# A change to a kernel

A Trainium2 kernel in raw Bass. Each change is traced through the code before it is run; then its result is given, and at the end why.

## The inputs

From the reference program:

~~~python
kernel_name = 'mk_macaron_d2_jaxref_r8_7416b0'
~~~

The reference program's inputs, by name, type and shape:

~~~text
L0_attn_x: float32 [4, 1024, 128]
L0_attn_Wq: float32 [128, 128]
L0_attn_bq: float32 [128]
L0_attn_Wk: float32 [128, 128]
L0_attn_bk: float32 [128]
L0_attn_Wv: float32 [128, 128]
L0_attn_bv: float32 [128]
L0_attn_Wo: float32 [128, 128]
L0_attn_bo: float32 [128]
L0_attn_projection: float32 [16, 32, 8]
L0_ffn_expert_sel: float32 [32, 128]
L0_ffn_keys: float32 [32, 128, 64]
L0_ffn_values: float32 [32, 64, 128]
L1_attn_P_q: float32 [16, 128, 64]
L1_attn_P_k: float32 [16, 128, 64]
L1_attn_P_v: float32 [16, 128, 64]
L1_attn_P_o: float32 [16, 128, 64]
L1_ffn_Wg: float32 [128, 8]
L1_ffn_W1: float32 [8, 128, 512]
L1_ffn_b1: float32 [8, 512]
L1_ffn_W2: float32 [8, 512, 128]
L1_ffn_b2: float32 [8, 128]
~~~

## The kernel

This version passes the check below. Parts that the changes do not touch are left out, as marked.

~~~python
from contextlib import ExitStack
from dataclasses import dataclass
from typing import Callable
import concourse.bass as bass
from concourse import mybir
F32 = mybir.dt.float32
F32R = mybir.dt.float32r
BF16 = mybir.dt.bfloat16
I32 = mybir.dt.int32
U32 = mybir.dt.uint32
ALU = mybir.AluOpType
ACT = mybir.ActivationFunctionType
AX = mybir.AxisListType
P = 128
BATCH, SEQ = 4, 1024
T = BATCH * SEQ
NT = T // P
BT = 4
BLK = BT * P
# ... lines 20 to 26 left out
KVW = HPC * HD0
# ... lines 28 to 34 left out
QT = SEQ // P
LOGIT_SCALE = 8.0
MASKED = 1e38
# ... lines 38 to 73 left out
def build(nc, I, out):
    top = ExitStack()
    def sb(name, shape, dt, stack=top):
        return stack.enter_context(nc.sbuf_tensor(name, shape, dt))
# ... lines 78 to 82 left out
        held.append(nc.alloc_semaphore(name))
        return held[-1]
    x = sb("x", [P, NT, P], F32)
    xh = sb("xh", [P, T], F32R)
    xl = sb("xl", [P, T], F32R)
    w32_mem = ExitStack()
    w32 = sb("w32", [P, 4, 2048], F32, w32_mem)
    w32_mem.close()
    wreg = sb("wreg", [P, 4, 2048], F32R)
    r = sb("r", [P, 2, BLK], F32)
    hg = sb("hg", [P, 2, BLK], F32)
    raw_mem = ExitStack()
    raw_all = sb("raw_all", [P, 4, H1 * DK], F32, raw_mem)
    raw_q, raw_k, raw_v, raw_o = (raw_all[:, k, :] for k in range(4))
    raw_mem.close()
    raw_flat = raw_all[:].rearrange("p a n -> p (a n)")
    HID = 5
    hidden = raw_flat[:, 0:HID * BLK].rearrange("p (s n) -> p s n", n=BLK)
    row_even = raw_flat[:, 4 * H1 * DK - 2 * BT * ROW:].rearrange("p (t c w) -> p t c w", t=BT, c=2)
    hh = sb("hh", [P, SLOTS, BLK], F32R)
    hl = sb("hl", [P, SLOTS, BLK], F32R)
    later_mem = ExitStack()
    later = sb("later", [P, T], F32, later_mem)
    later_mem.close()
    spare_sets_room = sb("spare_sets_room", [P, T], F32R)
    gate = sb("gate", [P, NT, 32], F32)
# ... lines 109 to 115 stand in the diff
    wg_centred = sb("wg_centred", [P, E1], F32)
    ln_eps = sb("ln_eps", [P, 1], F32)
    b1c = sb("b1c", [P, NF1], F32)
    b2c = sb("b2c", [P, E1], F32)
    kept_nb, kept_rs = sb("kept_nb", [P, NT], F32), sb("kept_rs", [P, NT], F32)
    weight2 = sb("weight2", [P, 2, NT], F32)
    answer = sb("answer", [P, 2, NT], I32)
    expert_of = sb("expert_of", [P, SPARSE + 2], I32)
    blank = sb("blank", [P, ROW], F32)
    row = sb("row", [P, BT, 2, ROW], F32)
    b1_now, b2_now = sb("b1_now", [P, 2, F1 // P], F32), sb("b2_now", [P, 2], F32)
    answer_to = sb("answer_to", [P, 2, BT], I32)
    rows = nc.dram_tensor("rows", [ROWS, ROW], F32, kind="Internal").ap()
    answers = nc.dram_tensor("answers", [2 * T, P], F32, kind="Internal").ap()
    st = sb("st", [P, BT, 6], F32)
    mv = sb("mv", [P, BT, 2], F32)
    var, rs, rt = (sb(n, [P, BT], F32) for n in ("var", "rs", "rt"))
    ed = sb("ed", [P, 2, BT, P], F32)
    xn = ed[:, 0]
    oT = ed[:, 1].rearrange("p t d -> p (t d)")
    psum = top.enter_context(nc.psum_tensor("psum", [P, 8, BLK], F32))
    def bank(k):
        return psum[:, k, :]
    def tiles(k):
        return psum[:, k, :].rearrange("p (t d) -> p t d", t=BT)
    def blk(i, n=BLK):
        return bass.ds(i * n, n)
    def spread_gates(pe, dst, i):
        for t in range(BT):
            one = gate[:, bass.ds(i * BT + t, 1), :].rearrange("p a e -> p (a e)")
            for c in range(P // E0):
                last = pe.matmul(dst[c * E0:(c + 1) * E0, t * P:(t + 1) * P], one, ident[:], start=True, stop=True)
# ... lines 148 to 197 left out
    def deviations(dve, then, some=slice(0, NT)):
# ... lines 199 to 222 left out
    def split_pe(pe, S, beside=None):
        for i in range(NB):
# ... lines 225 to 227 left out
            for t in range(BT):
                last = pe.transpose(tiles(i % 2)[:, t, :], ed[:, i % 2, t, :], ident[:])
# ... lines 230 to 280 left out
    def setup():
# ... lines 282 to 289 left out
        S = {n: sem("op_" + n) for n in names}
# ... lines 291 to 293 left out
        B_X, B_L, B_P, B_M, B_W, B_V = (0, 1), (2, 3), 4, 5, 6, 7
# ... lines 295 to 313 left out
            sp.dma_start(rawB1[:], I["L1_ffn_b1"].rearrange("e (q p) -> (e q) p", p=P)).then_inc(w_load, 16)
            sp.dma_start(rawB2[:], I["L1_ffn_b2"]).then_inc(w_load, 16)
            for k, n in enumerate("qkv"):
                sp.dma_start(rawA[:, k, :], I["L0_attn_W" + n]).then_inc(w_load, 16)
                sp.dma_start(bcol[:, k:k + 1], I["L0_attn_b" + n].rearrange("(p a) -> p a", a=1)).then_inc(w_load, 16)
            for k, n in enumerate("kv"):
                sp.dma_start(kv_bias[:, k * P:(k + 1) * P], I["L0_attn_b" + n].rearrange("(a p) -> a p", a=1).to_broadcast([P, P])
                             ).then_inc(w_load, 16)
            sp.dma_start(wo0[:], I["L0_attn_Wo"]).then_inc(w_load, 16)
            sp.dma_start(bo_all[:], I["L0_attn_bo"].rearrange("(a p) -> a p", a=1).to_broadcast([P, P])).then_inc(w_load, 16)
        def gpsimd(pool):
            n = 0
            def then(ins):
                nonlocal n
                n += 1
                ins.then_inc(fixed, 1)
                pool.wait_ge(fixed, n)
            def select(m, pattern, base, cm, op, fill):
                then(pool.affine_select(out=m, in_=m, compare_op=op, fill=fill, base=base,
                                        pattern=pattern, channel_multiplier=cm))
            then(pool.memset(ident[:], 0.0))
            select(ident[:], [[-1, P]], 0, 1, ALU.not_equal, 1.0)
            pool.memset(mean_of[:], 1.0 / P)
            pool.memset(ln_eps[:], LN_EPS)
            pool.memset(spare_p[:], 0.0).then_inc(consts, 1)
            then(pool.memset(before[:], 1.0))
# ... lines 340 to 346 stand in the diff
            select(pair_ones[:, H1 + 1:H1 + 2], [[0, 1]], -DK, 1, ALU.is_ge, 0.0)
            pool.iota(iota[:], [[1, 32]], base=0, channel_multiplier=0,
                      allow_small_or_imprecise_dtypes=True)
            pool.iota(iota8[:], [[1, E1]], base=-E1, channel_multiplier=0,
                      allow_small_or_imprecise_dtypes=True)
            pool.iota(answer[:], [[T, 2], [P, NT]], base=0, channel_multiplier=1)
            then(pool.memset(blank[:], 0.0))
            pool.memset(blank[:, P:], NOWHERE)
            then(pool.memset(headones[:], 1.0))
            v = headones[:].rearrange("p (g d) -> p g d", d=HD0)
            select(v, [[-HD0, H0], [0, HD0]], 0, 1, ALU.is_ge, 0.0)
            select(v, [[HD0, H0], [0, HD0]], HD0 - 1, -1, ALU.is_ge, 0.0)
            then(pool.memset(m32[:], 1.0))
            v = m32[:].rearrange("p (g d) -> p g d", d=HD0)
            select(v, [[-FEAT0, HPC], [0, HD0]], 0, 1, ALU.is_ge, 0.0)
            select(v, [[FEAT0, HPC], [0, HD0]], FEAT0 - 1, -1, ALU.is_ge, 0.0)
            then(pool.memset(ones32[:], 1.0))
            pool.wait_ge(p_load, 16)
            for c in range(NCH):
                then(pool.tensor_copy(bigP[:, c], rawP[:, c:c + 1, :].to_broadcast([P, H0, HD0])))
                select(bigP[:, c], [[-FEAT0, H0], [0, HD0]], FEAT0 * HPC * c, 1, ALU.is_ge, 0.0)
                select(bigP[:, c], [[FEAT0, H0], [0, HD0]], FEAT0 - 1 - FEAT0 * HPC * c, -1, ALU.is_ge, 0.0)
            pool.tensor_copy(iota[0:1, 0:1], iota[0:1, 0:1]).then_inc(consts, 1)
            def low(i):
                pool.wait_ge(S["xT_out"], i + 1)
                pool.wait_ge(S["xh_done"], i + 1)
                pool.tensor_tensor(xl[:, blk(i)], xT[:, blk(i)], xh[:, blk(i)].bitcast(F32), ALU.subtract)
            def rest_of(k, part, parts):
                hi, lo, w = weights[k]
                pool.wait_ge(cast, k + 1)
                step = w.shape[1] // parts
# ... lines 378 to 390 left out
        def tensor(pe):
            def turn(i):
                pe.wait_ge(S["xn_ready"], i + 1)
                wait_past(pe, S["xh_done"], i - 1)
                for t in range(BT):
                    last = pe.transpose(tiles(B_X[i % 2])[:, t, :], ed[:, i % 2, t, :], ident[:])
# ... lines 397 to 404 left out
            def small_ones():
# ... lines 406 to 408 left out
                for c in range(NCH):
                    last = pe.transpose(tiles(B_P)[:, c, :], bigP[:, c].rearrange("p h d -> p (h d)"), ident[:])
                last.then_inc(wp_done, 1)
                for k, n in enumerate((1, 0)):
                    last = pe.transpose(bank(B_W)[:, k * P:(k + 1) * P], rawA[:, n, :], ident[:])
                last.then_inc(wp_done, 1)
                pe.transpose(bank(B_M)[:, 0:NF1], rawB1[:], ident[0:NF1, 0:NF1])
                pe.transpose(bank(B_M)[:, NF1:NF1 + E1], rawB2[:], ident[0:E1, 0:E1])
# ... lines 417 to 430 left out
            pe.transpose(bank(B_P)[:, 0:E0], rawS[:], ident[0:E0, 0:E0]).then_inc(s_turned, 1)
# ... lines 432 to 442 left out
        def scalar(act):
# ... lines 444 to 460 left out
            def round_weights(k, load, count):
                hi, lo, w = weights[k]
                act.wait_ge(load, 16 * count)
# ... lines 464 to 472 left out
            def fold(k):
                act.wait_ge(folded, k + 1)
                if k < 2:
                    src = bank((B_V, B_W)[k])
                    act.activation(raw_fold[:, k, :], src, ACT.Copy).then_inc(fold_raw, 1)
                    act.activation((wkp, wqp)[k][:, 0], src, ACT.Copy).then_inc(fold_out, 1)
                elif k == 2:
                    act.activation(neg_bp[:], bank(B_P), ACT.Copy, scale=-1.0)
                    for c in range(NCH):
                        mine = slice(c * KVW, (c + 1) * KVW)
                        act.activation(bp_rows[mine, :], bank(B_P)[mine, c * P:(c + 1) * P], ACT.Copy)
                        act.activation(mask4[mine, :], headones[mine, :].rearrange("p (h d) -> p h d", d=HD0)
# ... lines 485 to 515 left out
            def then(ins):
                nonlocal n
                n += 1
                ins.then_inc(S["step"], 1)
                dve.wait_ge(S["step"], n)
# ... lines 521 to 554 left out
    def wait_past(e, semaphore, count):
        if not isinstance(count, int) or count > 0:
            e.wait_ge(semaphore, count)
# ... lines 558 to 561 left out
    def choose_gates(dve, k, S, gtok, left, parts=(0, 1, 2)):
# ... lines 563 to 577 left out
            dve.tensor_tensor(gate[:, blk(k, BT), :], gtok[:, :, 0:E0], left[:, :, 0:E0], ALU.subtract).then_inc(S["gate_set"], 1)
# ... lines 579 to 597 left out
    adj, both, sums, s1, s2 = (later[:, 8 * N + a:8 * N + a + w] for a, w in ((0, 2 * E1), (16, 2 * E1), (32, 2 * NT), (96, NT),
                                                                             (128, NT)))
# ... lines 600 to 603 left out
    def choose_step(dve, i, k, S, found):
# ... lines 605 to 617 left out
        def wide(v):
            return v[:].unsqueeze(2).to_broadcast([P, BT, E1])
        raw = found[:, RAW_AT:RAW_AT + BT * E1].rearrange("p (t e) -> p t e", t=BT)
        below = L[:, four, :]
        back8 = iota8[:].unsqueeze(1).to_broadcast([P, BT, E1])
        m1, m2 = (m16[:, c * E1:(c + 1) * E1, four].rearrange("p e t -> p t e") for c in range(2))
        before_e, behind_e = (run[:].rearrange("p (e k) -> p e k", e=E1 + 1)[:, a:a + E1, 0] for a in range(2))
        if k == 0:
            last = dve.tensor_reduce(most[:], raw, AX.X, ALU.max)
        elif k == 1:
            last = dve.tensor_tensor(below, raw, wide(most), ALU.subtract)
        elif k == 2:
            last = dve.scalar_tensor_tensor(eq[:], below, 0.0, back8, ALU.is_equal, ALU.mult)
        elif k in (3, 9):
            last = dve.tensor_reduce(top_at[:], eq[:], AX.X, ALU.min)
        elif k in (4, 10):
            last = dve.tensor_tensor(m1 if k == 4 else m2, back8, wide(top_at), ALU.is_equal)
        elif k == 5:
            last = dve.scalar_tensor_tensor(rest[:], m1, -3e38, below, ALU.mult, ALU.add)
        elif k == 6:
            last = dve.tensor_reduce(most[:], rest[:], AX.X, ALU.max)
        elif k == 7:
            last = dve.tensor_tensor(eq[:], rest[:], wide(most), ALU.is_equal)
# ... lines 641 to 650 left out
        elif k == 14:
            last = dve.tensor_tensor(place[:], place[:], shift[:].unsqueeze(2).to_broadcast([P, E1, 2 * BT]), ALU.add)
# ... lines 653 to 655 left out
        elif k == 16:
            last = dve.tensor_reduce(row_sum[:], place[:].rearrange("p e (c t) -> p c t e", c=2), AX.X, ALU.add)
# ... lines 658 to 671 left out
        at = i * BT + t
        last = act.activation(row_of(i)[:, t, :, 0:P], x[:, at:at + 1, :].to_broadcast([P, 2, P]), ACT.Identity,
                              bias=kept_nb[:, at:at + 1], scale=kept_rs[:, at:at + 1])
        last.then_inc(S["filled"], 1)
    def tag_rows(dve, i, S):
        wait_sent(dve, S, i)
        dve.tensor_copy(row_of(i)[:, :, :, P:].bitcast(I32), answer[:, :, blk(i, BT)].rearrange("p c t -> p t c").unsqueeze(3)
# ... lines 679 to 696 left out
    def experts(dve, S):
        n = 0
        def then(ins):
            nonlocal n
            n += 1
            ins.then_inc(S["end_step"], 1)
            dve.wait_ge(S["end_step"], n)
# ... lines 704 to 710 left out
        then(dve.tensor_tensor(near, shifted.unsqueeze(2).to_broadcast([P, 32, E1]),
                               last_of.unsqueeze(1).to_broadcast([P, 32, E1]), ALU.is_ge))
        then(dve.tensor_reduce(found, near, AX.X, ALU.add))
        then(dve.tensor_tensor(near, near, blocks.unsqueeze(1).to_broadcast([P, 32, E1]), ALU.mult))
        then(dve.tensor_reduce(first_of, near, AX.X, ALU.add))
# ... lines 716 to 724 left out
        def then(ins):
            nonlocal n
            n += 1
            ins.then_inc(S["pos_step"], 1)
            dve.wait_ge(S["pos_step"], n)
# ... lines 730 to 737 left out
    def answer_weights(dve, S):
        n = 0
        def then(ins):
            nonlocal n
            n += 1
            ins.then_inc(S["weight_step"], 1)
            dve.wait_ge(S["weight_step"], n)
        def wide(v):
            return v.unsqueeze(2).to_broadcast([P, NT, E1])
        M1, M2 = (m16[:, k * E1:(k + 1) * E1, :].rearrange("p e t -> p t e") for k in range(2))
        then(dve.tensor_tensor(pos2, pos2, adj[:].unsqueeze(2).to_broadcast([P, 2 * E1, NT]), ALU.add))
        then(dve.tensor_reduce(s1, G, AX.X, ALU.add))
        then(dve.reciprocal(s2, s1))
        then(dve.tensor_tensor(G, G, wide(s2), ALU.mult))
        then(dve.tensor_tensor(A, M1, M2, ALU.add))
        then(dve.tensor_tensor(A, A, G, ALU.mult))
        then(dve.tensor_reduce(s1, A, AX.X, ALU.add))
        then(dve.tensor_scalar(s1, s1, GATE_EPS, None, ALU.add))
        then(dve.reciprocal(s2, s1))
        then(dve.tensor_tensor(G, G, wide(s2), ALU.mult))
# ... lines 758 to 760 left out
        then(dve.tensor_reduce(sums, tmp.rearrange("p c e t -> p c t e"), AX.X, ALU.add))
        dve.tensor_scalar(weight2[:], sums, 0.5, None, ALU.mult).then_inc(S["weighted"], 1)
    def blank_rows(sp, blanked):
        with sp.Fori(0, ROWS // BLK) as k:
            sp.dma_start(rows[blk(k), :].rearrange("(t p) w -> p t w", p=P),
                         blank[:].unsqueeze(1).to_broadcast([P, BT, ROW])).then_inc(blanked, 16)
        sp.wait_ge(blanked, 16 * (ROWS // BLK))
    PAIRS = H1 // 2
# ... lines 769 to 781 left out
    def heads_pe(pe, H):
        pe.wait_ge(H["o_dealt"], 1)
        for k in range(2):
            for q in range(BT):
                last = pe.transpose(tiles(B_O[k])[:, q, :], dealt_o[:, (k * BT + q) * P:(k * BT + q + 1) * P], ident[:])
# ... lines 787 to 831 left out
    def gated(ph, ahead, choose_late, nf, up, dn, scale):
        names = ["up_done", "g_done", "g_copied", "hg_done", "hi_done", "lo_dve", "lo_pool", "dn_done", "oT_ready",
                 "back_done", "added", "xn_ready", "xT_done", "xh_done", "xl_done", "step", "blanked"]
        S = {n: sem(f"{ph}_{n}") for n in names}
# ... lines 836 to 864 left out
        def next_xT(pe, i):
            pe.wait_ge(S["xn_ready"], i + 1)
            wait_past(pe, S["xl_done"], i)
            for t in range(BT):
                last = pe.transpose(tiles(B_XT)[:, t, :], xn[:, t, :], ident[:])
# ... lines 870 to 898 left out
        def tensor(pe):
# ... lines 900 to 927 left out
            def back(i, first):
# ... lines 929 to 931 left out
                for t in range(BT):
                    last = pe.transpose(tiles(B_BACK)[:, t, :], oT[:, t * P:(t + 1) * P], ident[:])
# ... lines 934 to 1033 left out
    def sort_sems(ph, first):
        names = ("up_done", "g_done", "g_copied", "hid_done", "dn_done", "oT_ready", "back_done", "added", "step", "root", "scaled",
                 "xT_done", "xT_copied", "logit_done", "r_init", "pick_step", "place_step", "counted", "filled", "tagged", "spaced", "all_counted",
                 "end_step", "logits_scaled", "pos_step", "listed", "sorted", "exp_done")
        if first:
            names += ("routed", "gate_in", "cleared", "max_done", "top_set", "rest_set", "gate_set")
        S = {n: sem(f"{ph}_{n}") for n in names}
        S["sent"] = [sem(f"{ph}_sent{a}") for a in range(2)]
        return S
    def first_gates(S):
# ... lines 1044 to 1049 left out
        def squash(act, src):
            act.wait_ge(S["routed"], 1)
            act.activation(gtok[:, :, 0:E0], src[:, 0:P].rearrange("p (t e) -> p t e", t=BT), ACT.Sigmoid).then_inc(S["gate_in"], 1)
# ... lines 1053 to 1059 left out
        def copy(act, src):
            act.wait_ge(S["g_done"], 1)
            act.activation(hg[:, 1, :], src, ACT.Copy).then_inc(S["g_copied"], 1)
        return Gates(S, route, squash, choose, spread, copy)
    def sorted_ffn(S, nf, up, dn, relu, scale, first=False, ahead=None, closing=None, weights=None, used=()):
# ... lines 1065 to 1092 left out
        def tensor(pe):
# ... lines 1094 to 1122 left out
            def back(k):
# ... lines 1124 to 1127 left out
                for t in range(BT):
                    last = pe.transpose(tiles(B_TURN)[:, t, :], oT[:, t * P:(t + 1) * P], ident[:])
                last.then_inc(S["back_done"], 1)
            def turn_x(k):
                pe.wait_ge(S["added"], k + 1)
                for t in range(BT):
                    last = pe.transpose(tiles(B_TURN)[:, t, :], x[:, k * BT + t, :], ident[:])
# ... lines 1135 to 1143 left out
            def count(k):
# ... lines 1145 to 1150 left out
            for i in range(PERIODS):
                for j in range(nf):
# ... lines 1153 to 1164 left out
                    for k in last_apart(i, j, COUNT, LAST_COUNT):
                        count(k)
# ... lines 1167 to 1177 left out
        def scalar(act):
# ... lines 1179 to 1225 left out
            act.activation(G, L, ACT.Exp).then_inc(S["exp_done"], 1)
        def vector(dve):
# ... lines 1228 to 1280 left out
            dve.tensor_tensor(L, L, kept_rs[:].unsqueeze(2).to_broadcast([P, NT, E1]), ALU.mult).then_inc(S["logits_scaled"], 1)
            positions(dve, S)
        def gpsimd(pool):
# ... lines 1284 to 1289 left out
            for k in range(NB):
# ... lines 1291 to 1293 left out
                if k == 0:
                    for one in used:
                        pool.sem_clear(one)
# ... lines 1297 to 1306 left out
    UNROLL = SEQ // BLK
# ... lines 1308 to 1349 left out
    def linear_kv(ahead, late):
        names = ("kv_done", "f_done", "biased", "squared", "reduced", "rooted", "n_set", "inv", "spread", "scaled", "f_ready", "cleared",
                 "sums_done", "fin_step", "y_ready", "turned", "kept", "summed", "ks_read", "w_load")
        S = {n: sem(f"a0_{n}") for n in names}
# ... lines 1354 to 1366 left out
        def turn(pe, b):
            pe.wait_ge(S["y_ready"], b + 1)
            wait_past(pe, S["ks_read"], b)
            for k in range(2):
                last = pe.transpose(bank(B_T)[:, k * P:(k + 1) * P], y_sums[:, k * P:(k + 1) * P], ident[:])
# ... lines 1372 to 1377 left out
        def tensor(pe):
# ... lines 1379 to 1383 left out
            def keys_values(i):
                wait_past(pe, S["biased"], 2 * i)
                pe.wait_ge(ahead["xl_done"], i + 1)
                for t in range(BT):
                    half = t % 2 * 2 * P
                    token_major(bank(B_KV[t // 2])[:, half:half + 2 * P], KVT, i * BT + t).then_inc(S["kv_done"], 1)
# ... lines 1390 to 1393 left out
            def sums(i):
# ... lines 1395 to 1403 left out
                for t in range(BT):
                    for k in range(2):
                        for c in range(NCH):
                            if k == 0:
                                mine = v_scaled[:, i % 2, t * P + c * KVW:t * P + (c + 1) * KVW]
                            else:
                                mine = k_inv[i % 2][:, t, c, :]
                            last = pe.matmul(bank(B_X[b % 2])[c * KVW:(c + 1) * KVW, k * KVN:(k + 1) * KVN], mine,
                                             feat_k[i % 2][:, t, c, :], start=(u == 0 and t == 0 and k == 0),
                                             stop=(u == UNROLL - 1 and t == BT - 1), skip_group_check=True)
# ... lines 1414 to 1438 left out
        def gpsimd(pool):
# ... lines 1440 to 1443 left out
            for i in range(NB):
# ... lines 1445 to 1449 left out
                pool.tensor_tensor(xb, xb, bo_all[:].unsqueeze(1).to_broadcast([P, BT, P]), ALU.add)
        def scalar(act):
            for i in range(NB):
# ... lines 1453 to 1460 left out
                act.activation(k_inv[i % 2].rearrange("p t c (h d) -> p (t c h) d", d=HD0),
                               rn[:].unsqueeze(2).to_broadcast([P, BT * H0, HD0]), ACT.Copy).then_inc(S["spread"], 1)
                if i == 1:
                    late.scalar(act)
        def keep(dve, b):
            dve.wait_ge(S["turned"], b + 1)
            dve.tensor_tensor(kvbd[:, b].rearrange("p k (c w) -> p (k c) w", c=NCH),
                              bank(B_T)[:, 0:2 * P].rearrange("p (g w) -> p g w", w=KVW),
                              m32[:].unsqueeze(1).to_broadcast([P, 2 * NCH, KVW]), ALU.mult).then_inc(S["kept"], 1)
# ... lines 1470 to 1484 left out
        def vector(dve):
            def bias(i, a):
# ... lines 1487 to 1489 left out
                dve.tensor_tensor(kv_raw[:, :, 2 * a:2 * a + 2, :], bank(B_KV[a]).rearrange("p (t k n) -> p k t n", t=2, k=2),
                                  kv_bias[:].rearrange("p (k n) -> p k n", k=2).unsqueeze(2).to_broadcast([P, 2, 2, P]), ALU.add
# ... lines 1492 to 1498 left out
            def norms(i, n):
                if n == 0:
                    dve.wait_ge(S["squared"], i + 1)
                    wait_past(dve, S["rooted"], i)
                    dve.tensor_reduce(k_sum[:], k_sq.rearrange("p (g d) -> p g d", d=HD0), AX.X, ALU.add
# ... lines 1504 to 1513 left out
            def then(ins):
                nonlocal n
                n += 1
                ins.then_inc(S["fin_step"], 1)
                dve.wait_ge(S["fin_step"], n)
            def finish(b):
# ... lines 1520 to 1524 left out
                then(dve.tensor_reduce(v_sum[:], own_four[:], AX.X, ALU.add))
# ... lines 1526 to 1530 left out
                dve.tensor_scalar(y_sums[:, P:], y_sums[:, P:], YAT_EPS * SEQ, None, ALU.add).then_inc(S["y_ready"], 1)
# ... lines 1532 to 1575 left out
    def linear_q(ahead, end_pe, end_dve, gates):
        names = ("q_done", "squared", "nn_done", "rooted", "n_set", "s_done", "relu_done", "num_done", "den_done", "num_set", "den_step",
                 "den_set", "d_turned", "inv", "wide", "w_turned", "o_ready", "y_done", "added", "step", "root", "scaled", "xn_ready",
                 "xT_done", "xT_out", "xl_done")
        S = {n: sem(f"a0q_{n}") for n in names}
# ... lines 1581 to 1584 left out
        def turn_wide(pe, i):
            pe.wait_ge(S["wide"], i + 1)
            for t in range(BT):
                last = pe.transpose(tiles(B_T)[:, t, :], r_wide[:, t * P:(t + 1) * P], ident[:])
# ... lines 1589 to 1597 left out
        def next_xT(pe, i):
            pe.wait_ge(S["xn_ready"], BT * (i + 1))
            wait_past(pe, S["xT_out"], i)
            for t in range(BT):
                last = pe.transpose(tiles(B_XT)[:, t, :], xn[:, t, :], ident[:])
            last.then_inc(S["xT_done"], 1)
        def tensor(pe):
# ... lines 1605 to 1615 left out
            def attend(i, k):
# ... lines 1617 to 1621 left out
                for c in range(NCH):
                    mine = slice(c * KVW, (c + 1) * KVW)
                    last = pe.matmul(bank((B_NUM, B_DEN)[k])[mine, :], kvbd[:, i // UNROLL, k, mine], feat_q[i % 2][:, c, :],
                                     start=True, stop=True)
                last.then_inc(S["den_done" if k else "num_done"], 1)
            def turn_den(i):
# ... lines 1628 to 1633 left out
                for t in range(BT):
                    last = pe.transpose(tiles(B_T)[:, t, :], q_den[:, t * P:(t + 1) * P], ident[:])
# ... lines 1636 to 1672 left out
        def widen(act, i):
            act.wait_ge(S["inv"], i + 1)
            wait_past(act, S["w_turned"], i)
            act.activation(r_wide.rearrange("p (g d) -> p g d", d=HD0), rn[:].unsqueeze(2).to_broadcast([P, BT * H0, HD0]),
                           ACT.Copy).then_inc(S["wide"], 1)
# ... lines 1678 to 1746 left out
        def inverse(dve, i):
            dve.wait_ge(S["d_turned"], i + 1)
            wait_past(dve, S["wide"], i)
# ... lines 1750 to 1841 left out
        S = {n: sem(f"{ph}_{n}") for n in names}
# ... lines 1843 to 1845 left out
    def moe_experts(S, before):
# ... lines 1847 to 1857 left out
        class Block:
            def __init__(self, g, c, loop):
                self.g, self.c, self.loop = g, c, loop
                self.n, self.odd, self.half = 2 * g + c, c % 2, g + c // 2
# ... lines 1862 to 1867 left out
        def iterations(e, one):
            for c in (-1, 0, 1):
                one(Block(0, c, False))
            with e.Fori(1, (SPARSE - 1) // 2) as g:
                for a in range(2):
                    one(Block(g, a, True))
            for c in range(SPARSE - 1, SPARSE + 2):
                one(Block(0, c, False))
        def sync(sp):
# ... lines 1877 to 1879 left out
            def one(b):
# ... lines 1881 to 1885 left out
                if back.there():
                    if back.past(2):
                        sp.wait_ge(y_sent[back.odd], 16 * BT * back.half)
                    sp.dma_start(answer_to[:, back.odd, :].unsqueeze(2), rows_from(sp, back)[:, :, P:].bitcast(I32),
# ... lines 1890 to 1893 left out
            iterations(sp, one)
        def tensor(pe):
            def turn(b):
                pe.wait_ge(x_load[b.odd], 16 * (b.half + 1))
                if b.past(1):
                    pe.wait_ge(S["xl_done"], b.n)
                for t in range(BT):
                    last = pe.transpose(tiles(B_XT)[:, t, :], x_in[:, b.odd, t, :], ident[:])
# ... lines 1902 to 1925 left out
            def back(b):
# ... lines 1927 to 1929 left out
                for t in range(BT):
                    last = pe.transpose(tiles(B_BACK)[:, t, :], yT[:, t * P:(t + 1) * P], ident[:])
                last.then_inc(S["back_done"], 1)
            def one(b):
# ... lines 1934 to 1943 left out
            iterations(pe, one)
        def scalar(act):
# ... lines 1946 to 1972 left out
            def one(b):
# ... lines 1974 to 1985 left out
            iterations(act, one)
        def vector(dve):
# ... lines 1988 to 2018 left out
            def leave(b):
                dve.wait_ge(S["back_done"], b.n + 1)
                if b.past(2):
                    dve.wait_ge(y_sent[b.odd], 16 * BT * b.half)
                dve.tensor_copy(y_row[:, b.odd], tiles(B_BACK)).then_inc(S["y_out"], 1)
            def one(b):
# ... lines 2025 to 2053 left out
            iterations(dve, one)
            dve.wait_ge(before["exp_done"], 1)
            answer_weights(dve, S)
        def gpsimd(pool):
            def one(b):
                out = b + -2
                if out.there():
                    pool.wait_ge(S["y_out"], out.n + 1)
                    pool.wait_ge(to_load[out.odd], 16 * (out.half + 1))
# ... lines 2063 to 2072 left out
            for c in range(SPARSE + 2):
                one(Block(0, c, False))
        return Stage(S, tensor, scalar, vector, gpsimd, sync)
    def moe_combine(before, S, beside=None):
# ... lines 2077 to 2238 left out
        def tensor(pe):
            if final:
                return
            for i in range(NB):
                if i == 2 * PAIR + 1:
                    beside.next(pe)
                if i in by_act:
                    pe.wait_ge(S["xn_act"], by_act.index(i) + 1)
                else:
                    pe.wait_ge(S["xn_dve"], by_dve.index(i) + 1)
                if i == 2 * PAIR:
                    beside.out(pe)
                for t in range(BT):
                    last = pe.transpose(tiles(B_XT[i])[:, t, :], normal[:, i * BT + t, :], ident[:])
# ... lines 2253 to 2256 left out
    def softmax_diagonal(split, used):
        names = ("projected", "out_act", "out_dve", "k_hi", "k_lo", "q_hi", "q_lo", "multiplied", "scored", "mx_done", "diag_in",
                 "exp_done", "own_turned", "arg_set", "all_exp", "inverted", "p_set", "p_kept", "blanked")
        S = {n: sem(f"a1_{n}") for n in names}
        sets = [w[:].rearrange("p s n -> p (s n)")[:, k * SEQ:(k + 1) * SEQ] for w in (hh, hl) for k in range(2)]
        spare_sets = [spare_sets_room[:, k * SEQ:(k + 1) * SEQ] for k in range(4)]
        KH, KL, QH, QL = zip(sets, spare_sets)
        KF = (r[:].rearrange("p s n -> p (s n)"), row[:].rearrange("p s c w -> p (s c w)")[:, 0:SEQ])
# ... lines 2265 to 2267 left out
        arg, esum = gate[:, :, 0:H1], gate[:, :, H1:]
        PER = BATCH
        UNITS = PAIRS * PER
        BANKS = 8
        PROJECT = (("q", 1), ("k", 1), ("k", 0), ("q", 0))
        NP = len(PROJECT)
        ORDER = (1, 5, 6, 4, 2, 3, 7)
        LITTLE = {1: (1,), 2: (2, 0), 3: (3,)}
        DIAG, QUARTERS = 1, 4
# ... lines 2277 to 2281 left out
            return NP + u * PER_UNIT
        def project_bank(v, k):
            return (k if v == 0 else before_unit(v - 1) + k) % BANKS
        def first_bank(u, n):
            at = before_unit(u) + (NP if u < UNITS - 1 else 0) + sum(BANKS_OF[:n])
            return at % BANKS
        def scored_before(u, n, a):
            return u * NS + 2 * n + a
        def wide(q):
            return (q + 1) * P
        def big_scores(u, n, a):
            k = first_bank(u, n) + 2 * a
            return psum[:, k % BANKS:k % BANKS + 2, 0:wide(ORDER[n]) // 2]
        def small_scores(u, n, q, a):
            at = 3 * P if q == 0 else 0
            return psum[:, (first_bank(u, n) + a) % BANKS, at:at + wide(q)]
        def kept_at(w, u, q, a):
            g, b = which(u)
            return w[:, b * QT + q:b * QT + q + 1, 2 * g + a:2 * g + a + 1].rearrange("p t a -> p (t a)")
        def spare_of(u, a):
            return psum[:, (first_bank(u, ORDER.index(DIAG)) + a) % BANKS, 2 * P:]
        def which(u):
            return u % PAIRS, u // PAIRS
        def turned_own(src):
            return src.rearrange("p (k c e) -> p c k e", k=2, c=QUARTERS)[:, :, :, 0:H1]
        last_user = {}
# ... lines 2308 to 2320 stand in the diff
            e.wait_ge(S["projected"], v * NP + k + 1)
            wait_past(e, S["multiplied"], v - 1 if kind == "k" else v)
        def gpsimd(pool):
            def split(v):
                s = v % 2
                wait_out(pool, v, "k")
                if v >= 2:
                    pool.wait_ge(S["scored"], (v - 1) * NS)
                pool.tensor_copy(KH[s], KF[s]).then_inc(S["k_hi"], 1)
                pool.wait_ge(S["k_hi"], v + 1)
                pool.tensor_tensor(KL[s], KF[s], KH[s].bitcast(F32), ALU.subtract).then_inc(S["k_lo"], 1)
                wait_out(pool, v, "q")
                pool.tensor_copy(QH[s], QF).then_inc(S["q_hi"], 1)
                pool.wait_ge(S["q_hi"], v + 1)
                pool.tensor_tensor(QL[s], QF, QH[s].bitcast(F32), ALU.subtract).then_inc(S["q_lo"], 1)
                wait_past(pool, S["scored"], v and scored_before(v - 1, ORDER.index(DIAG), 1) + 1)
                pool.tensor_tensor(prod, QF, KF[s], ALU.mult).then_inc(S["multiplied"], 1)
            split(0)
            for u in range(1, UNITS):
                split(u)
                if u == UNITS // 2:
                    pool.wait_ge(S["blanked"], 16 * (ROWS // BLK))
                    for one in used:
                        pool.sem_clear(one)
        def sync(sp):
            blank_rows(sp, S["blanked"])
        def open_pe(pe):
            for k in range(NP):
                project(pe, 0, k)
        def next_pe(pe):
# ... lines 2351 to 2358 stand in the diff
            copy_out_dve(dve, 0)
        def turn_own(pe, b, dst):
            pe.wait_ge(S["diag_in"], (b + 1) * PAIRS)
            for k in range(2):
                last = pe.transpose(dst[:, k * P:(k + 1) * P], own[:, b % 2, k * P:(k + 1) * P], ident[:])
            return last
        def project(pe, v, k):
            kind, half = PROJECT[k]
            g, b = which(v)
            wh, wl = (all_w[:, 2 * (kind == "k") + w, g * P:(g + 1) * P] for w in range(2))
            at = slice(b * SEQ + half * BLK, b * SEQ + (half + 1) * BLK)
# ... lines 2370 to 2376 stand in the diff
        def tensor(pe):
            def passes(u):
                s = u % 2
# ... lines 2380 to 2385 stand in the diff
                steps = [(p, k) for p in range(3) for k in range(2)]
# ... lines 2387 to 2394 stand in the diff
                        last.then_inc(S["scored"], 1)
                for m in range(len(steps) + SKEW):
                    if m < len(steps):
                        step(0, m)
                    if m >= SKEW:
                        step(1, m - SKEW)
            def diagonals(u):
                g, b = which(u)
                pe.wait_ge(S["multiplied"], u + 1)
                for c in range(QUARTERS):
                    last = pe.matmul(spare_of(u, 1)[32 * c:32 * (c + 1), :], pair_ones[:, H1 - 2 * g:3 * H1 - 2 * g],
                                     prod[:, c * 2 * P:(c + 1) * 2 * P], start=True, stop=True)
# ... lines 2407 to 2415 stand in the diff
                            if p == 2 and q == LITTLE[ORDER[n]][-1] and q != DIAG:
                                last.then_inc(S["scored"], 1)
                if ORDER[n] == DIAG:
                    g, b = which(u)
                    if g == 0 and b > 0:
                        last = turn_own(pe, b - 1, spare_of(u, 0))
                    last.then_inc(S["scored"], 1)
                    diagonals(u)
            for u in range(UNITS):
                if 0 < u < UNITS - 1:
                    for k in range(NP):
                        project(pe, u + 1, k)
                if u == 0:
                    pe.wait_ge(split["xl_done"], NB)
                pe.wait_ge(S["k_lo"], u + 1)
                pe.wait_ge(S["q_lo"], u + 1)
                for n, q in enumerate(ORDER):
                    if q >= BT:
                        big(u, n)
                    else:
                        little(u, n)
# ... lines 2437 to 2448 stand in the diff
            return w[:, b * QT:(b + 1) * QT, :]
        def exp_own(act, b):
            act.wait_ge(S["arg_set"], b + 1)
            act.activation(batch_of(arg, b), batch_of(arg, b), ACT.Exp).then_inc(S["all_exp"], 1)
        def invert(dve, b):
            dve.wait_ge(S["exp_done"], (b + 1) * PAIRS * NS)
            dve.reciprocal(batch_of(esum, b), batch_of(esum, b)).then_inc(S["inverted"], 1)
        def divide(dve, b):
            dve.wait_ge(S["inverted"], b + 1)
            dve.wait_ge(S["all_exp"], b + 1)
            dve.tensor_tensor(batch_of(arg, b), batch_of(arg, b), batch_of(esum, b), ALU.mult).then_inc(S["p_set"], 1)
        def keep(dve, b):
            dve.wait_ge(S["p_set"], b + 1)
            dve.tensor_copy(batch_of(esum, b), batch_of(arg, b)).then_inc(S["p_kept"], 1)
        def arguments(dve, b, src):
            all_t = batch_of(arg, b).rearrange("p (c k) e -> p c k e", k=2)
            dve.wait_ge(S["exp_done"], (b + 1) * PAIRS * NS)
            dve.tensor_tensor(all_t, all_t, turned_own(src), ALU.subtract).then_inc(S["arg_set"], 1)
        B_OWN = 6
        def end_pe(pe, j):
            if j == 0:
                pe.wait_ge(S["exp_done"], UNITS * NS)
                turn_own(pe, PER - 1, bank(B_OWN)).then_inc(S["own_turned"], 1)
        def end_act(act, j):
            if j == 3:
                exp_own(act, PER - 1)
        def end_dve(dve, j):
            if j == 1:
                invert(dve, PER - 1)
            if j == 2:
                dve.wait_ge(S["own_turned"], 1)
                arguments(dve, PER - 1, bank(B_OWN)[:, 0:2 * P])
            if j == 5:
                divide(dve, PER - 1)
            if j == 6:
                keep(dve, PER - 1)
        def scalar(act):
            def exps(u, q, a, src):
                return act.activation(src, src, ACT.Exp, bias=kept_at(arg, u, q, a), scale=-1.0,
                                      accum_out=kept_at(esum, u, q, a))
            for u in range(UNITS):
                if u < UNITS - 1:
                    copy_out_act(act, u + 1)
                for n, q in enumerate(ORDER):
                    if n == 2 and u > 0 and u % PAIRS == 0:
                        exp_own(act, u // PAIRS - 1)
                    for a in range(2):
                        act.wait_ge(S["mx_done"], scored_before(u, n, a) + 1)
                        if q >= BT:
                            last = exps(u, q, a, big_scores(u, n, a))
                        else:
                            for one in LITTLE[q]:
                                last = exps(u, one, a, small_scores(u, n, one, a).unsqueeze(1))
# ... lines 2502 to 2509 stand in the diff
                    if b >= 2:
                        dve.wait_ge(S["arg_set"], b - 1)
                    last = dve.tensor_copy(own[:, b % 2, :], spare_of(u, 1))
                else:
                    dve.wait_ge(S["diag_in"], u)
                    last = dve.tensor_tensor(own[:, b % 2, :], spare_of(u, 1), own[:, b % 2, :], ALU.add)
                last.then_inc(S["diag_in"], 1)
            for u in range(UNITS):
                if u < UNITS - 1:
                    copy_out_dve(dve, u + 1)
                for n, q in enumerate(ORDER):
                    done = u // PAIRS - 1
                    if done >= 0 and n == 1 and u % PAIRS == 0:
                        invert(dve, done)
                    if done >= 0 and n == 1 and u % PAIRS == 1:
# ... lines 2525 to 2542 stand in the diff
    whole = sb("whole", [P, E1], I32)
    iota8 = sb("iota8", [P, E1], F32)
    ffn = dict(nf=NF0, up=(f_uph, f_upl), scale=0.5)
    heads = dict(nf=NF2, up=(v_h, v_l), scale=1.0)
    def program():
        opening, choose_late = setup()
        ffn_1, late = gated("f0", opening.S, choose_late, dn=(f_dnh, f_dnl), **ffn)
        keys, end_pe, end_dve = linear_kv(ffn_1.S, late)
        over = list(held)
        sort_S = sort_sems("f1", True)
        began = len(held)
        queries, q_late = linear_q(keys.S, end_pe, end_dve, first_gates(sort_S))
        over += held[began:]
        sort = sorted_ffn(sort_S, dn=f_dn, relu=True, first=True, ahead=queries.S, closing=q_late, weights=keys.S["w_load"], used=over, **ffn)
        free.extend(over)
        names = ("scaled", "summed", "added", "step", "measured", "gathered", "root", "shifted", "xn_act", "xn_dve", "xT_done", "xh_done",
                 "xl_done")
        split = {n: sem("m0c_" + n) for n in names}
        split["y_in"] = [sem(f"m0c_y_in{a}") for a in range(4)]
        E = experts_sems("m0e")
        used = [one for n, k in E.items() if n != "y_sent" for one in (k if isinstance(k, list) else [k])] + split["y_in"]
        E2 = dict(E, y_sent=[sem(f"m1e_y_sent{a}") for a in range(2)])
        experts_of = moe_experts(E, sort.S)
        softmax, unit_first, closing = softmax_diagonal(split, used)
        combine = moe_combine(experts_of.S, split, unit_first)
        sort_2 = sorted_ffn(sort_sems("a1o", False), dn=o_dn, relu=False, ahead=softmax.S, closing=closing, **heads)
        experts_2 = moe_experts(E2, sort_2.S)
        last = {n: sem("m1c_" + n) for n in ("summed", "added", "stored")}
# ... lines 2571 to 2643 left out
_OUTS = [((BATCH, SEQ, P), 'float32')]
def kernel(**inputs):
# ... lines 2646 to 2651 left out
    for name in _INS:
        a = _np.ascontiguousarray(inputs[name])
        arrays[f"in_{name}_dram"] = a
        args[name] = nc.dram_tensor(f"in_{name}_dram", a.shape, _mybir.dt.from_np(a.dtype), kind="ExternalInput").ap()
    (shape, dtype), = _OUTS
    out = nc.dram_tensor("out_0_dram", shape, _mybir.dt.from_np(_np.dtype(dtype)), kind="ExternalOutput").ap()
# ... lines 2658 to 2660 left out
~~~

## The check

Each version is built for the chip and then run in the instruction-level simulator with its race detector on. The run must end, and the outputs must be finite and agree with the reference within bounds. A version can fail by a data race, a semaphore race, a deadlock, NaN or inf, wrong values, a read of memory that it has not written, or a refusal by the build. The simulator fills memory that was never written with NaN and refuses most reads of bytes that still belong to an earlier tile. The race detector takes semaphore waits and drains, with what follows from them, as order. Queue order serves between TensorE's matmuls and transposes, except in the row-tile case below; on another engine it does not order a compute instruction's write after an earlier compute instruction's read, whatever the distance. It also counts as data races, when nothing orders them, two engines on one PSUM bank and 32-partition quadrant, reads included; two matmuls from different row tiles of one tiling mode into one bank and quadrant; and two Pool instructions in which different Q7 cores both read or both write the same 16 partitions, the cores being counted from each operand's start partition. A wait on an engine's compute instruction covers its earlier compute instructions. Most reads of SBUF or PSUM bytes last written under another tensor's name are refused, padding included.

## Change 1, to the kernel above

~~~diff
--- before.py
+++ after.py
@@ -109,7 +109,8 @@
     ident = sb("ident", [P, P], F32)
     before = sb("before", [P, P], BF16)
     onesb = sb("onesb", [P, P], BF16)
-    cmask = sb("cmask", [P, SEQ], BF16)
+    cmask = sb("cmask", [P, P], BF16)
+    ident16 = sb("ident16", [P, P], BF16)
     pair_ones = sb("pair_ones", [P, 3 * H1], F32)
     iota = sb("iota", [P, 32], F32)
     sel32 = sb("sel32", [P, E0], F32)
@@ -340,7 +341,8 @@
             select(before[:], [[1, P]], 0, -1, ALU.is_gt, 0.0)
             pool.memset(onesb[:], 1.0)
             then(pool.memset(cmask[:], 0.0))
-            select(cmask[:, SEQ - P:], [[-1, P]], 0, 1, ALU.is_ge, MASKED)
+            select(cmask[:], [[-1, P]], 0, 1, ALU.is_ge, MASKED)
+            then(pool.tensor_copy(ident16[:], ident[:]))
             then(pool.memset(pair_ones[:], 0.0))
             then(pool.memset(pair_ones[:, H1:H1 + 2], 1.0))
             select(pair_ones[:, H1:H1 + 1], [[0, 1]], DK - 1, -1, ALU.is_ge, 0.0)
@@ -2308,13 +2310,16 @@
         def wait_bank(pe, k, freed, count):
             if k in last_user:
                 pe.wait_ge(*last_user[k])
-            last_user[k] = (S[freed], count)
+            last_user[k] = (freed, count)
+        BY_ACT = (("k", 0),)
+        def out_sem(kind, half):
+            return S["out_act" if (kind, half) in BY_ACT else "out_dve"]
         def out_count(v, kind, half):
-            mine = [k for k, h in PROJECT if h == half]
-            return v * len(mine) + mine.index(kind) + 1
-        def wait_out(pool, v, kind):
-            pool.wait_ge(S["out_act"], out_count(v, kind, 0))
-            pool.wait_ge(S["out_dve"], out_count(v, kind, 1))
+            mine = [one for one in PROJECT if (one in BY_ACT) == ((kind, half) in BY_ACT)]
+            return v * len(mine) + mine.index((kind, half)) + 1
+        def wait_out(e, v, kind):
+            for half in range(2):
+                e.wait_ge(out_sem(kind, half), out_count(v, kind, half))
         def copy_of(v, kind, half):
             return (KF[v % 2] if kind == "k" else QF)[:, half * BLK:(half + 1) * BLK]
         def wait_copy(e, v, k, kind):
@@ -2351,8 +2356,8 @@
             for k in range(NP):
                 project(pe, 1, k)
         def open_out(pe):
-            pe.wait_ge(S["out_act"], out_count(0, "q", 0))
-            pe.wait_ge(S["out_dve"], out_count(0, "k", 1))
+            wait_out(pe, 0, "k")
+            wait_out(pe, 0, "q")
         def open_act(act):
             copy_out_act(act, 0)
         def open_dve(dve):
@@ -2370,7 +2375,7 @@
             to = project_bank(v, k)
             if k == 0 and v < 2:
                 pe.wait_ge(split["xl_done"], 2 if v == 0 else 4)
-            wait_bank(pe, to, "out_dve" if half else "out_act", out_count(v, kind, half))
+            wait_bank(pe, to, out_sem(kind, half), out_count(v, kind, half))
             pe.matmul(bank(to), wh, xl[:, at], start=True, stop=False)
             pe.matmul(bank(to), wl, xh[:, at], start=False, stop=False)
             pe.matmul(bank(to), wh, xh[:, at], start=False, stop=True).then_inc(S["projected"], 1)
@@ -2380,6 +2385,8 @@
                 return ((QH[s], KL[s]), (QL[s], KH[s]), (QH[s], KH[s]))
             def head(w, a, at, n):
                 return w[a * DK:(a + 1) * DK, at:at + n]
+            def hide(diagonal):
+                pe.matmul(diagonal, ident16[:], cmask[:], start=False, stop=False, skip_group_check=True)
             def big(u, n):
                 q = ORDER[n]
                 half = wide(q) // 2
@@ -2387,8 +2394,10 @@
                 def step(a, m):
                     p, k = steps[m]
                     qs, ks = passes(u)[p]
+                    if (p, k) == (2, 1):
+                        hide(big_scores(u, n, a)[:, 1, half - P:half])
                     if p == 0:
-                        wait_bank(pe, (first_bank(u, n) + 2 * a + k) % BANKS, "exp_done", scored_before(u, n, a) + 1)
+                        wait_bank(pe, (first_bank(u, n) + 2 * a + k) % BANKS, S["exp_done"], scored_before(u, n, a) + 1)
                     last = pe.matmul(big_scores(u, n, a)[:, k, :], head(qs, a, q * P, P),
                                      head(ks, a, k * half, half), start=(p == 0), stop=(p == 2))
                     if m == len(steps) - 1:
@@ -2407,9 +2416,12 @@
                 last.then_inc(S["scored"], 1)
             def little(u, n):
                 for a in range(2):
-                    wait_bank(pe, (first_bank(u, n) + a) % BANKS, "exp_done", scored_before(u, n, a) + 1)
+                    wait_bank(pe, (first_bank(u, n) + a) % BANKS, S["exp_done"], scored_before(u, n, a) + 1)
                 for q in LITTLE[ORDER[n]]:
                     for p, (qs, ks) in enumerate(passes(u)):
+                        if p == 2:
+                            for a in range(2):
+                                hide(small_scores(u, n, q, a)[:, wide(q) - P:])
                         for a in range(2):
                             last = pe.matmul(small_scores(u, n, q, a), head(qs, a, q * P, P), head(ks, a, 0, wide(q)),
                                              start=(p == 0), stop=(p == 2))
@@ -2437,12 +2449,12 @@
             pe.wait_ge(S["exp_done"], UNITS * NS - 2)
         def copy_out_act(act, v):
             for k, (kind, half) in enumerate(PROJECT):
-                if half == 0:
+                if (kind, half) in BY_ACT:
                     wait_copy(act, v, k, kind)
                     act.activation(copy_of(v, kind, half), bank(project_bank(v, k)), ACT.Copy).then_inc(S["out_act"], 1)
         def copy_out_dve(dve, v):
             for k, (kind, half) in enumerate(PROJECT):
-                if half == 1:
+                if (kind, half) not in BY_ACT:
                     wait_copy(dve, v, k, kind)
                     dve.tensor_copy(copy_of(v, kind, half), bank(project_bank(v, k))).then_inc(S["out_dve"], 1)
         def batch_of(w, b):
@@ -2502,8 +2514,12 @@
                         last.then_inc(S["exp_done"], 1)
         def vector(dve):
             def lowest(u, q, a, src):
-                mask = cmask[:, SEQ - wide(q):].rearrange("p (k n) -> p k n", k=src.shape[1])
-                return dve.tensor_tensor_reduce(src, src, mask, 1.0, 3e38, ALU.add, ALU.min, kept_at(arg, u, q, a))
+                return dve.tensor_reduce(kept_at(arg, u, q, a), src, AX.XY, ALU.min)
+            def lowest_two(u, n, q):
+                g, b = which(u)
+                at = 3 * P if q == 0 else 0
+                src = psum[:, first_bank(u, n):first_bank(u, n) + 2, at:at + wide(q)]
+                return dve.tensor_reduce(arg[:, b * QT + q, 2 * g:2 * g + 2], src, AX.X, ALU.min)
             def add_own(u):
                 g, b = which(u)
                 if g == 0:
@@ -2525,18 +2541,20 @@
                         divide(dve, done)
                     if done >= 0 and n == 3 and u % PAIRS == 1:
                         keep(dve, done)
-                    for a in range(2):
-                        dve.wait_ge(S["scored"], scored_before(u, n, a) + 1)
-                        if q == DIAG and a == 0 and u > 0 and u % PAIRS == 0:
-                            arguments(dve, u // PAIRS - 1, spare_of(u, 0))
-                        if q == DIAG and a == 1:
-                            add_own(u)
-                        if q >= BT:
-                            last = lowest(u, q, a, big_scores(u, n, a))
-                        else:
-                            for one in LITTLE[q]:
-                                last = lowest(u, one, a, small_scores(u, n, one, a).unsqueeze(1))
-                        last.then_inc(S["mx_done"], 1)
+                    if q >= BT:
+                        for a in range(2):
+                            dve.wait_ge(S["scored"], scored_before(u, n, a) + 1)
+                            lowest(u, q, a, big_scores(u, n, a)).then_inc(S["mx_done"], 1)
+                        continue
+                    dve.wait_ge(S["scored"], scored_before(u, n, 0) + 1)
+                    if q == DIAG and u > 0 and u % PAIRS == 0:
+                        arguments(dve, u // PAIRS - 1, spare_of(u, 0))
+                    dve.wait_ge(S["scored"], scored_before(u, n, 1) + 1)
+                    if q == DIAG:
+                        add_own(u)
+                    for one in LITTLE[q]:
+                        last = lowest_two(u, n, one)
+                    last.then_inc(S["mx_done"], 2)
         opening = Opening(open_pe, open_act, open_dve, open_out, next_pe)
         closing = Beside(end_pe, end_act, end_dve)
         return Stage(S, tensor, scalar, vector, gpsimd, sync), opening, closing
~~~

### Trace

1. The diff, hunk by hunk.
   - Buffers: `cmask` goes from [P, SEQ] to [P, P] bf16, and `ident16` [P, P] bf16 is new.
   - Setup, Pool: the select now covers all of `cmask`, and `ident16` is copied from `ident`.
   - Helpers: `last_user` holds a semaphore object. `BY_ACT`, `out_sem`, `out_count` and `wait_out` are re-keyed.
   - `open_out`: PE now calls `wait_out` for "k" and "q".
   - `project`: `wait_bank` takes `out_sem(kind, half)`.
   - `big` and `little`: `hide` matmuls add the mask in the score banks.
   - Copies: ACT keeps only ("k", 0), and DVE takes the other three.
   - `lowest`: now `tensor_reduce` over XY. `lowest_two` reads two banks and writes two columns of `arg`.
   - DVE loop: restructured, with one `mx_done` increment of 2 for little steps.

2. Space and setup. `cmask` drops from 2048 to 256 bytes per partition and `ident16` adds 256, so the total shrinks. `ident16` reads `ident` after `then(...)` and `select(ident...)` have waited on `fixed`, and it is itself waited. The select keeps 0 where p - j >= 0 and puts `MASKED` elsewhere, the same triangle as the old last 128 columns. PE first reads both tensors in `hide`, after `pe.wait_ge(S["k_lo"], u + 1)`. That is a much later Pool increment, and a wait on an engine's compute instruction covers its earlier compute instructions. Both tensors are fully written under their own names.

3. Does `hide` put the mask in the right columns? The product is ident16.T @ cmask = cmask. For q = 4, half = 320: bank k=1 holds keys 320 to 639 and the diagonal block is 512 to 639, local 192:320, which is `half - P:half`. For q = 7, half = 512 gives 384:512, inside one bank. In little, q = 2 gives 256:384, and q = 0 begins at column 384 with width 128 and offset 0. All match.

4. Does `hide` accumulate, or overwrite? It has `start=False` and comes before the p = 2 matmul. The p = 0 matmul with `start=True` had already set the bits on every column. The Trainium skill's PSUM page states that a matmul without `first_mm` adds where the bit is set. In step ORDER 2, q = 0 starts in the bank that holds q = 2 only after q = 2 has finished, so cleared bits hurt nothing. Identity zeros times 1e38 are 0, and 1e38 fits bf16 and fp32, so there is no inf. exp(-1e38 + min) is 0, as before.

5. Row tiles: `head` uses rows a*DK to (a+1)*DK, while `hide` uses all 128. Is this an unordered pair in one bank and quadrant? The counted conflict is between different row tiles of one tiling mode, and a full-height matmul is another mode whose rows overlap both halves. The two heads go to different banks (`first_bank + a`, or `+ 2 * a + k`). In `diagonals`, full-height matmuls already follow a=1 head matmuls into the same bank with no PE completion wait between. The reverse direction is new, but queue order serves where there are not two row tiles of one mode. Closed on those terms.

6. Copy counts. `PROJECT` is q1, k1, k0, q0. ACT does k0, so its count is v + 1. DVE does q1, k1, q0, with counts 3v+1, 3v+2, 3v+3, in the loop order of `copy_out_dve`. At v = 0, `open_out` waits act >= 1, dve >= 2, dve >= 3, dve >= 1: all four copies. At v = 5, Pool waits act 6 and dve 17 for k, then dve 18 and 16 for q. Each semaphore has one incrementing engine, so no wait can be met by another's increment.

7. Can DVE's new q0 copy deadlock? At the top of unit u it waits `projected` >= 4(u+1)+4 and `multiplied` >= u+1. PE issues the four projections together before unit u's scores, and for u > 0 their banks were last freed by earlier units' `exp_done`. `multiplied` for unit u needs the copies of u, made one unit earlier, and DIAG scores of unit u-1. The q1 copy already had that `multiplied` wait. At opening, `open_pe` issues all four projections, and only k == 0 waits on `xl_done`. No cycle forms. QF's definition and earlier users are left out. Half 1 was already DVE's and half 0 moves from ACT to DVE, so the printed lines show no missing order.

8. `lowest_two` slices `first_bank : first_bank + 2`, while `small_scores` wraps modulo 8. Could the first bank be 7? `big_scores` slices `k % BANKS : k % BANKS + 2` unwrapped, two banks at k and at k+2, and big steps have even starts. `BANKS_OF` is left out, but little steps use two banks each between even big starts, and NP = 4. The start is thus at most 6 and the slice ends at 8. In bounds.

9. Order of the two-bank read. For q = 3, `scored` gets one increment per head and DVE waits for both. For DIAG, the first comes after all scores plus `turn_own`, the second after `diagonals`. Between them `arguments` reads bank fb while `diagonals` writes fb+1, which are disjoint. `lowest_two` runs after both waits. ACT waits `mx_done` at base+1, then base+2, and the jump of 2 meets both after DVE's reads. `add_own` and `arguments` are earlier on DVE and so are covered. Big steps with a=0: ACT works on fb and fb+1 while DVE reads fb+2 and fb+3. PE reuse still waits on `exp_done`.

10. `mx_done` totals stay 2 per step. The `continue` skips only the little branch, and the `done` work precedes it. An increment of 2 is a question, because the Trainium skill's overview says compute semaphores go by 1. Semaphores are counters with >= waits, and nothing printed refuses 2, so it remains a small build risk.

11. Operand legality. `tensor_reduce` reads one PSUM tensor and writes fp32 SBUF. XY over [P, 2, half] gives one value into [P, 1]. X over [P, 2, wide] gives [P, 2] into `arg[:, b*QT+q, 2g:2g+2]`, the same places as `kept_at` for a = 0 and 1. The bf16 `hide` writes fp32 PSUM as its own instruction. All three `wait_bank` callers pass semaphore objects.

12. Weighing. No certain fault was found. The riskiest new access is `hide` into a bank with 64-row neighbours, closed by the mode difference and overlapping rows. Next is the two-bank minimum, closed by `dve.wait_ge(S["scored"], scored_before(u, n, 1) + 1)`. The forecast is a pass, with the remainder on row-tile rules and on unseen earlier users of QF.

Verdict before the run: it passes the check (chance of passing: 80 in 100).

### Result

The version passed the check. It also gave the right result on a Trainium2 chip.

## Why change 1 passed

A near version failed with a data race:

~~~text
PsumBankConflict: PSUM bank conflict (core 0): Activation READ(psum) and the earlier DVE READ(psum) both use PSUM bank 1, partitions 0-31, and nothing orders them: the earlier instruction is DVE instruction #1874 and engine Activation is only synchronized with DVE instructions through #1873.
Prior Instruction I-16160 : DVE TensorCopy out=[dt.float32@own_set:[[512, 128], [1, 256]]] in=[dt.float32@psum_set+768:[[4096, 128], [1, 256]]]  update:S[f0_back_done]++1
[cut]
~~~

From that version to this one:

~~~diff
--- before.py
+++ after.py
@@ -2551,9 +2551,9 @@
                         arguments(dve, u // PAIRS - 1, spare_of(u, 0))
                     dve.wait_ge(S["scored"], scored_before(u, n, 1) + 1)
+                    if q == DIAG:
+                        add_own(u)
                     for one in LITTLE[q]:
                         last = lowest_two(u, n, one)
                     last.then_inc(S["mx_done"], 2)
-                    if q == DIAG:
-                        add_own(u)
         opening = Opening(open_pe, open_act, open_dve, open_out, next_pe)
         closing = Beside(end_pe, end_act, end_dve)
~~~

The place that could most easily have broken is the restructured DVE loop. For the DIAG step, `add_own(u)` reads `spare_of(u, 1)`, columns 256 to 511 of the bank that also holds head 1's scores. ACT reads that bank in `exps` once `act.wait_ge(S["mx_done"], scored_before(u, n, a) + 1)` passes.

The order is kept by placement. `if q == DIAG: add_own(u)` stands before `last = lowest_two(u, n, one)`, and `last.then_inc(S["mx_done"], 2)` is on the final minimum. A wait on an engine's compute instruction covers its earlier compute instructions, so ACT starts after both DVE reads. The kernel before the change had the same protection: `add_own(u)` preceded the a=1 minimum and its increment.

The near version put `add_own(u)` after the increment. Its message names a DVE TensorCopy into `own_set` from `psum_set+768`, which is bank 1 (512) plus 256, the `g == 0` copy in `add_own`. ACT was ordered only through #1873, likely the minimum carrying `mx_done`, while the copy is #1874. The ACT read is likely head 1's exp.

The rule, from the check and the Trainium skill's PSUM page, is that two engines on one bank and 32-partition quadrant conflict even when both only read, whatever the columns.

The trace in hindsight. The deciding step is 9: "`add_own` and `arguments` are earlier on DVE and so are covered" is exactly what the near version breaks. Step 12 ranked `hide` as the riskiest access, while the near failure lay in the DVE order that step 9 closed.

Steps 7 and 8 rested on left-out lines: QF's definition and `BANKS_OF`. The pass settles for the check that the two-bank slice stays in bounds, that an increment of 2 builds, and that `hide` beside the per-head matmuls is accepted. The separate chip run gave right results with the same program.

To carry over. When per-head semaphore increments are merged or moved, check that every read of the same PSUM bank by that engine, even of other columns, comes before the instruction whose increment lets another engine into the bank.
